# A change to a kernel

A Trainium2 kernel in raw Bass. Each change is traced through the code before it is run; then its result is given, and at the end why.

## The inputs

The reference program's inputs, by name, type and shape:

~~~text
x: float32 [3125, 256]
src: int32 [100000]
dst: int32 [100000]
node_type_24: int32 [3125]
L0_gnn_emb: float32 [24, 256]
L0_gnn_le_W1: float32 [1024, 512]
L0_gnn_le_b1: float32 [1024]
L0_gnn_ln_g: float32 [1024]
L0_gnn_ln_b: float32 [1024]
L0_gnn_le_W2: float32 [256, 1024]
L0_gnn_le_b2: float32 [256]
L0_gnn_W1: float32 [256, 256]
L0_gnn_al1: float32 [4, 64]
L0_gnn_ar1: float32 [4, 64]
L0_gnn_b1: float32 [256]
L0_gnn_W2: float32 [256, 256]
L0_gnn_al2: float32 [4, 64]
L0_gnn_ar2: float32 [4, 64]
L0_gnn_b2: float32 [256]
L0_ffn_gate_w: float32 [256, 8]
L0_ffn_gate_b: float32 [8]
L0_ffn_w1: float32 [8, 256, 1024]
L0_ffn_b1: float32 [8, 1024]
L0_ffn_w2: float32 [8, 1024, 256]
L0_ffn_b2: float32 [8, 256]
L1_gnn_W_w: float32 [256, 256]
L1_gnn_W_b: float32 [256]
L1_gnn_U_w: float32 [256, 256]
L1_gnn_U_b: float32 [256]
L1_gnn_V_w: float32 [256, 256]
L1_gnn_V_b: float32 [256]
L1_gnn_attn_l: float32 [256]
L1_gnn_attn_r: float32 [256]
L1_gnn_gamma: float32 [256]
L1_gnn_beta: float32 [256]
L1_ffn_W1: float32 [256, 1024]
L1_ffn_b1: float32 [1024]
L1_ffn_Wg: float32 [1024, 8]
L1_ffn_bg: float32 [8]
L1_ffn_Wd: float32 [8, 1024, 256]
L1_ffn_bd: float32 [8, 256]
~~~

## The kernel

This version passes the check below. Parts that the changes do not touch are left out, as marked.

~~~python
from contextlib import ExitStack
import numpy as np
import concourse.bass as bass
from concourse import mybir
F32 = mybir.dt.float32
BF16 = mybir.dt.bfloat16
I32 = mybir.dt.int32
U32 = mybir.dt.uint32
ALU = mybir.AluOpType
ACT = mybir.ActivationFunctionType
AX = mybir.AxisListType
ds = bass.ds
P = 128
N = 3125
D = 256
NB = -(-N // P)
# ... lines 17 to 20 left out
ET = 4
EG = ET * P
NG = (E + NB * (EG - 1)) // EG
UN = 4
NG = -(-NG // UN) * UN
GC = -(-NG // P)
H = 4
# ... lines 28 to 30 left out
F = 1024
FC = F // P
KC = D // P
NE = 8
CAP = max(1, -(-5 * N // (4 * NE)))
# ... lines 36 to 67 left out
QC = QR + QM
QB = -(-N // 32)
NG4 = NB * QC
RR = 4
RING = 12
QP = 32
ST = 3 * QP
# ... lines 75 to 109 left out
    def sb(name, shape, dt=F32):
        return ctx.enter_context(nc.sbuf_tensor(stage + name, shape, dt))
# ... lines 112 to 120 left out
    def sem(name):
        sems.append(nc.alloc_semaphore(stage + name))
        return sems[-1]
# ... lines 124 to 143 left out
        self.nc, self.C, self.A, self.p = nc, C, A, p
# ... lines 145 to 231 left out
        sb, ps, sem = alloc(nc, ctx, "sort_")
# ... lines 233 to 320 left out
        for kc in range(KC):
# ... lines 322 to 325 left out
def stage_encode_count(nc, C, A):
    with ExitStack() as ctx:
        sb, ps, sem = alloc(nc, ctx, "encode_")
        w1 = sb("w1", [P, KC, F]); w21 = sb("w21", [P, FC, D + 2 * H]); b21 = sb("b21", [P, D + 2 * H]); lab_w = sb("lab_w", [ST, F], BF16)
# ... lines 330 to 332 left out
        s_w = sem("s_w")
# ... lines 334 to 578 left out
        sb, ps, sem = alloc(nc, ctx, "mix_")
        one = sb("one", [P, 1])
        xn = [sb(f"xn{k}", [P, D]) for k in range(2)]
        oh = [sb(f"ohl{k}", [P, ST]) for k in range(2)]
        xT = [sb(f"xT{k}", [P, KC * P]) for k in range(2)]
# ... lines 584 to 833 left out
        sb, ps, sem = alloc(nc, ctx, f"scores{layer}_")
# ... lines 835 to 904 left out
        sb, ps, sem = alloc(nc, ctx, f"dense{layer}_")
# ... lines 906 to 1021 left out
def stage_attend(nc, C, A, table, layer):
    with ExitStack() as ctx:
        sb, ps, sem = alloc(nc, ctx, f"attend{layer}_")
# ... lines 1025 to 1027 left out
        oh = [sb(f"oh{k}", [P, ET, P]) for k in range(2)]
# ... lines 1029 to 1239 left out
def stage_between(nc, C, A):
    with ExitStack() as ctx:
        sb, ps, sem = alloc(nc, ctx, "between_")
# ... lines 1243 to 1248 left out
        s_w = sem("s_w"); s_wa = sem("s_wa"); s_wac = sem("s_wac"); s_den = sem("s_den"); s_h = sem("s_h")
# ... lines 1250 to 1252 left out
        with nc.Block(no_gpsimd_drain=True) as block:
# ... lines 1254 to 1288 left out
            def _(act):
                act.wait_ge(s_w, 64)
                for b in range(NB):
# ... lines 1292 to 1294 left out
                    for c in range(KC):
                        nc.scalar.activation(hT[b % 2][:, c * P:c * P + P], p_t[b % 2][:, c * P:c * P + P], ACT.Relu, bias=cols[:, c:c + 1]).then_inc(s_tc, 1)
            @block.tensor
            def _(pe):
                def turn(b):
                    pe.wait_ge(s_h, b + 1)
                    if b >= 2:
                        pe.wait_ge(s_tc, (b - 1) * KC)
# ... lines 1303 to 1310 left out
                for b in range(NB):
                    pe.wait_ge(s_tc, (b + 1) * KC)
# ... lines 1313 to 1319 left out
def stage_route(nc, C, A):
    with ExitStack() as ctx:
        sb, ps, sem = alloc(nc, ctx, "route_")
        bias = sb("bias2", [P, D]); den = sb("den2", [P, NB * H])
# ... lines 1324 to 1327 left out
        xT = [sb(f"xTr{k}", [P, KC * P]) for k in range(2)]
# ... lines 1329 to 1337 left out
        s_w = sem("s_w"); s_pl = sem("s_pl"); s_v = sem("s_v"); s_e1 = sem("s_e1"); s_e2 = sem("s_e2"); s_e3 = sem("s_e3")
        s_st = sem("s_st"); s_mv = sem("s_mv"); s_var = sem("s_var"); s_std = sem("s_std"); s_inv = sem("s_inv"); s_top = sem("s_top")
        s_xa = sem("s_xa"); s_t = sem("s_t"); s_tc = sem("s_tc"); s_l = sem("s_l"); s_lc = sem("s_lc"); s_one = sem("s_one"); s_cs = sem("s_cs")
        s_ex0 = sem("s_ex0"); s_ex1 = sem("s_ex1"); s_lane = sem("s_lane"); s_mark = sem("s_mark"); s_in = sem("s_in"); s_tab = sem("s_tab"); s_out = sem("s_out"); s_xad = sem("s_xad"); s_nil = sem("s_nil"); s_low = sem("s_low"); s_part = sem("s_part"); s_sum = sem("s_sum")
        s_fill = sem("s_fill"); s_next = sem("s_next")
        with nc.Block(no_gpsimd_drain=True) as block:
            @block.sync
            def _(sp):
                sp.dma_start(bias[:, :], A["b2"].partition_broadcast(P)).then_inc(s_w, 16)
# ... lines 1347 to 1356 left out
                for e in range(2):
                    sp.dma_start(C.ew2[e][:, :, :], A["ew2"][e * F:(e + 1) * F, :].rearrange("(c p) f -> p c f", p=P)).then_inc(s_next, 16)
                sp.dma_start(C.eb2[:, :], A["eb2"].rearrange("e d -> (e d)").partition_broadcast(P)).then_inc(s_next, 16)
                sp.dma_start(C.eb1[:, :, :], A["eb1"].rearrange("e (c p) -> p e c", p=P), allow_slow_non_contiguous=True).then_inc(s_next, 16)
# ... lines 1361 to 1366 left out
            def _(gp):
                nc.gpsimd.memset(C.edst[:, :], -1).then_inc(s_fill, 1)
                nc.gpsimd.memset(up[:, :], 1.0).then_inc(s_pl, 1)
                nc.gpsimd.iota(vali[:, :], pattern=[[P, NB]], base=0, channel_multiplier=1).then_inc(s_pl, 1)
# ... lines 1371 to 1379 left out
            def _(v):
# ... lines 1381 to 1390 left out
                nc.vector.memset(nil[:, :], 0.0).then_inc(s_nil, 1)
                nc.vector.tensor_scalar(hi[:, :], C.iota[:, 0:NB], float(-NB), None, ALU.add).then_inc(s_nil, 1)
# ... lines 1393 to 1398 left out
                def shifted(b):
                    v.wait_ge(s_e1, b + 1)
                    nc.vector.tensor_tensor(t1[b % 2][:, :], t1[b % 2][:, :], bias[:, :], ALU.add).then_inc(s_e2, 1)
# ... lines 1402 to 1437 left out
                v.wait_ge(s_l, NB)
# ... lines 1439 to 1441 left out
                nc.vector.tensor_reduce(top[:, :], lg[:, :, :], AX.X, ALU.max).then_inc(s_top, 1)
                nc.vector.tensor_scalar(ahead[:, :], C.iota[:, 0:NE], float(-NE), None, ALU.add).then_inc(s_top, 1)
# ... lines 1444 to 1449 left out
                nc.vector.tensor_reduce(ixf[:, :], cand[:, :, :], AX.X, ALU.min).then_inc(s_top, 1)
# ... lines 1451 to 1458 left out
                nc.vector.tensor_reduce(sm[:, :], ex[:, :, :], AX.X, ALU.add).then_inc(s_v, 1)
# ... lines 1460 to 1473 left out
                nc.vector.tensor_reduce(pos[:, :], pos3[:, :, :], AX.X, ALU.add).then_inc(s_v, 1)
# ... lines 1475 to 1491 left out
                nc.vector.tensor_tensor(intile[:, :, :], C.iota[:, 0:NX].unsqueeze(1).broadcast_to([P, NB, NX]),
# ... lines 1493 to 1508 left out
                for b in range(0, NB, 5):
                    nc.vector.tensor_tensor(inlane[:, b:b + 5, :], C.iota[:, 0:P].unsqueeze(1).broadcast_to([P, 5, P]),
# ... lines 1511 to 1524 left out
            def _(act):
                for b in range(NB + 1):
# ... lines 1527 to 1529 left out
                    if b >= 1:
                        act.wait_ge(s_t, b)
                        if b >= 3:
                            act.wait_ge(s_l, b - 2)
                        nc.scalar.copy(xT[(b - 1) % 2][:, :], p_t[(b - 1) % 2][:, 0:KC * P]).then_inc(s_tc, 1)
# ... lines 1535 to 1540 left out
            def _(pe):
                pe.wait_ge(s_w, 48)
                def turn(b):
                    pe.wait_ge(s_xa, b + 1)
                    if b >= 2:
                        pe.wait_ge(s_tc, b - 1)
                    for c in range(KC):
                        t = nc.tensor.transpose(p_t[b % 2][:, c * P:c * P + P], xa[:, b, c * P:c * P + P], C.ident[:, :])
                    t.then_inc(s_t, 1)
                turn(0)
                for b in range(NB):
                    if b + 1 < NB:
                        turn(b + 1)
                    pe.wait_ge(s_tc, b + 1)
                    for kc in range(KC):
                        t = nc.tensor.matmul(p_l[:, b * NE:b * NE + NE], xT[b % 2][:, kc * P:kc * P + P], gw[:, kc, :], start=(kc == 0), stop=(kc == KC - 1))
                    t.then_inc(s_l, 1)
# ... lines 1558 to 1564 left out
                for n in range(10):
                    nc.tensor.matmul(p_t[n % 2][:, :], nil[:, 0:P], nil[:, :], start=True, stop=True)
# ... lines 1567 to 1574 left out
def stage_experts(nc, C, A):
    with ExitStack() as ctx:
        sb, ps, sem = alloc(nc, ctx, "experts_")
        TS = TF + 1; wide = [P] * TF + [LEFT]
        w1, w2, b1, b2, dst = C.ew1, C.ew2, C.eb1, C.eb2, C.edst
        xi = C.exi
        xT = sb("xTe", [P, KC, CAP]); hT = sb("hTe", [P, FC, CAP])
# ... lines 1582 to 1585 left out
        s_t = sem("s_t"); s_tc = sem("s_tc"); s_h = sem("s_h"); s_hc = sem("s_hc")
# ... lines 1587 to 1594 left out
        lead = sb("elead", [P, QN]); first = sb("efirst", [P, QN]); jump = sb("ejump", [P, QN]); past = sb("epast", [P, QN]); full4 = sb("efull4", [P, NB])
        none = sb("enone", [P, NB]); where = sb("ewhere", [P, NB]); wherei = sb("ewherei", [P, NB + 1], I32)
        beyond = sb("ebeyond", [P, QN]); spilt = sb("espilt", [P, QN]); upper = sb("eupper", [P, QN]); spare = sb("espare", [P, 1]); whereg = sb("ewhereg", [P, 1])
# ... lines 1598 to 1603 stand in the diff
                          C.edges[ds(off, P * QR), :].rearrange("(p c) t -> p (c t)", c=QR)).then_inc(s_ix, 16)
        with nc.Block(no_gpsimd_drain=True) as block:
            @block.sync
            def _(sp):
                quarters = [0]
                def some_quarters(n):
                    for q in range(quarters[0], min(QN // 2, quarters[0] + n)):
# ... lines 1611 to 1616 stand in the diff
                        sp.wait_ge(s_h, (e + 1) * FC)
                        sp.dma_start(w1[k][:, :, :], A["ew1"][(e + 2) * D:(e + 3) * D, :].rearrange("(c p) f -> p c f", p=P)).then_inc(s_w1[k], 16)
                    if e == 0:
                        sp.wait_ge(s_edge0, 1)
                    some_quarters(9)
                    if e + 2 < NE:
                        sp.wait_ge(s_y, (e + 1) * TS)
                        sp.dma_start(w2[k][:, :, :], A["ew2"][(e + 2) * F:(e + 3) * F, :].rearrange("(c p) f -> p c f", p=P)).then_inc(s_w2[k], 16)
# ... lines 1625 to 1631 left out
            def _(gp):
                nc.gpsimd.iota(basei[:, :], pattern=[[P // H, QN]], base=0, channel_multiplier=0).then_inc(s_base, 1)
                nc.gpsimd.iota(sloti[:, :], pattern=[[0, 1]], base=0, channel_multiplier=1).then_inc(s_base, 1)
# ... lines 1635 to 1661 left out
                nc.gpsimd.tensor_copy(C.b3S[QP:QP + 1, :], b3[:, :]).then_inc(s_bs, 1)
                gp.wait_ge(s_bs, 5)
                nc.gpsimd.tensor_tensor(b3[:, :], b3[:, :], b3m[:, :], ALU.subtract).then_inc(s_bs, 1)
# ... lines 1665 to 1670 stand in the diff
                def boundaries():
                    nc.vector.tensor_scalar(qi[:, :], dst[:, :], QP.bit_length() - 1, None, ALU.arith_shift_right).then_inc(s_b, 1)
                    v.wait_ge(s_b, 1)
# ... lines 1674 to 1676 left out
                    nc.vector.tensor_scalar(relb[:, :], C.iota[:, 0:QN + 1], q0[:, 0:1], None, ALU.subtract).then_inc(s_b, 1)
# ... lines 1678 to 1698 left out
                def starts():
# ... lines 1700 to 1731 left out
                    nc.vector.tensor_reduce(where[:, :], by(past), AX.X, ALU.add).then_inc(s_m, 1)
# ... lines 1733 to 1752 left out
                    nc.vector.tensor_reduce(whereg[:, :], past[:, :], AX.X, ALU.add).then_inc(s_m, 1)
# ... lines 1754 to 1761 left out
                def shared(p, bias, share, out, w):
                    done, n = tiles[0] + 1, 6 * tiles[0]
                    tiles[0] += 1
                    nc.vector.tensor_tensor(y[0:w, :], p, bias, ALU.add).then_inc(s_yc, 1)
# ... lines 1766 to 1797 left out
            def _(act):
                for e in range(NE):
                    act.wait_ge(s_t, e + 1)
                    nc.scalar.copy(xT[:, :, :], p_t[:, :, 0:CAP]).then_inc(s_tc, 1)
                    for c in range(FC):
                        act.wait_ge(s_h, e * FC + c + 1)
                        nc.scalar.activation(hT[:, c, :], p_h[:, c % 2, 0:CAP], ACT.Relu, bias=b1[:, e, c:c + 1]).then_inc(s_hc, 1)
            @block.tensor
            def _(pe):
                def turn(e):
                    k = e % 2
                    pe.wait_ge(s_x[k], 16 * TS * (e // 2 + 1))
                    if e >= 1:
                        pe.wait_ge(s_tc, e)
# ... lines 1812 to 1816 left out
                def hidden(e):
                    k = e % 2
                    pe.wait_ge(s_tc, e + 1)
                    if e >= 2:
                        pe.wait_ge(s_w1[k], 16 * (e // 2))
                    for c in range(FC):
                        n = e * FC + c
                        if n >= 2:
                            pe.wait_ge(s_hc, n - 1)
                        for kc in range(KC):
                            m = nc.tensor.matmul(p_h[:, c % 2, 0:CAP], w1[k][:, kc, c * P:c * P + P], xT[:, kc, :], start=(kc == 0), stop=(kc == KC - 1))
                        m.then_inc(s_h, 1)
                        if n == FC - 2:
                            pe.wait_ge(s_q, 2)
                            pe.wait_ge(s_b, QK + 6)
                            nc.tensor.matmul(p_q[:, 0:QN + 2], onesq[:, :], below[:, :], start=True, stop=True).then_inc(s_tot, 1)
# ... lines 1833 to 1850 left out
def stage_gated_in(nc, C, A):
    with ExitStack() as ctx:
        sb, ps, sem = alloc(nc, ctx, "gated_in_")
# ... lines 1854 to 1857 left out
        row = [sb(f"rowg{k}", [P, 2 * D]) for k in range(2)]; us = [sb(f"us{k}", [P, D]) for k in range(2)]
# ... lines 1859 to 1863 left out
        s_w = sem("s_w"); s_yb = [sem(f"s_yb{k}") for k in range(4)]; s_y = sem("s_y"); s_ya = sem("s_ya"); s_st = sem("s_st"); s_var = sem("s_var"); s_std = sem("s_std")
        s_one = sem("s_one"); s_xn = sem("s_xn"); s_t = sem("s_t"); s_tc = sem("s_tc"); s_a = sem("s_a"); s_row = sem("s_row"); s_x = sem("s_x")
# ... lines 1866 to 1868 left out
        with nc.Block(no_gpsimd_drain=True) as block:
            @block.sync
            def _(sp):
# ... lines 1872 to 1878 left out
                def back(b, k):
                    sp.wait_ge(s_row, b * 3 + 1)
                    sp.wait_ge(s_pass, b * 2 + 2)
                    sp.dma_start(C.tab3[ds(b * P, P), :], row[k][:, :]).then_inc(s_rowd[k], 16)
# ... lines 1883 to 1917 left out
            def _(v):
# ... lines 1919 to 1940 left out
                def back(b, k):
# ... lines 1942 to 1944 left out
                    nc.vector.tensor_tensor(row[k][:, 0:D], p_a[k][:, 0, 0:D], al[:, :], ALU.mult).then_inc(s_row, 1)
# ... lines 1946 to 1964 left out
            def _(act):
# ... lines 1966 to 1973 left out
                def normal(b, k):
# ... lines 1975 to 1978 left out
                    nc.scalar.activation(xn[k][:, :], C.X[:, b * D:(b + 1) * D], ACT.Identity, bias=off[:, b:b + 1], scale=rstd[:, b:b + 1]).then_inc(s_xn, 1)
                def back(b, k):
# ... lines 1981 to 1983 left out
                    nc.scalar.copy(xT[k][:, :], p_t[k][:, 0:KC * P]).then_inc(s_tc, 1)
                def taken(b, k):
# ... lines 1986 to 1988 left out
                    nc.scalar.copy(row[k][:, D:2 * D], p_a[k][:, 1, D:2 * D]).then_inc(s_pass, 1)
# ... lines 1990 to 2003 left out
            def _(pe):
# ... lines 2005 to 2011 left out
                def turn(b, k):
                    pe.wait_ge(s_xn, b + 1)
                    if b >= 2:
                        pe.wait_ge(s_tc, b - 1)
                    for c in range(KC):
                        t = nc.tensor.transpose(p_t[k][:, c * P:c * P + P], xn[k][:, c * P:c * P + P], C.ident[:, :])
                    t.then_inc(s_t, 1)
                def products(b, k):
                    pe.wait_ge(s_tc, b + 1)
# ... lines 2021 to 2023 left out
                    for a, lo, w in ((0, 0, D), (1, D, 2 * D)):
                        for kc in range(KC):
                            nc.tensor.matmul(p_a[k][:, a, 0:w], xT[k][:, kc * P:kc * P + P], w3[:, kc, lo:lo + w], start=(kc == 0), stop=False)
# ... lines 2027 to 2033 left out
    return eng.If(eng.value_load(C.even[0:1, 0:1], min_val=0, max_val=1) == want)
def stage_strips(nc, C, A):
# ... lines 2036 to 2049 stand in the diff
        p_sg = [ps(f"p_sg{k}", [P, 2 * D]) for k in range(2)]; p_h = ps("p_h", [P, F])
        s_g = [sem(f"s_g{k}") for k in range(RING)]
        Gs = sb("Gs", [P, 1, 2 * D]); s_gs = sem("s_gs")
        s_row = [sem(f"s_row{k}") for k in range(RR)]; s_ip = sem("s_ip"); s_wr = [sem(f"s_wr{k}") for k in range(3)]; s_oT = sem("s_oT"); s_nil = sem("s_nil"); s_oh = sem("s_oh"); s_b = sem("s_b"); s_t = sem("s_t")
# ... lines 2054 to 2060 stand in the diff
        def rowed(b):
            return G[NE + 1][:, :, :].rearrange("p h d -> p (h d)")[:, 0:F] if b == NB - 2 else C.hrow[:, :]
        def hidden(b):
            return G[NE][:, :, :].rearrange("p h d -> p (h d)") if b == NB - 1 else HT
# ... lines 2065 to 2098 left out
        with nc.Block(no_gpsimd_drain=True) as block:
            @block.sync
            def _(sp):
                with when_even(C, sp, 1):
                    def load_row(g):
                        if g >= RR:
                            sp.wait_ge(s_oT, g - RR + 1)
                        sp.dma_start(row[g % RR][:, :, :].rearrange("p j e -> p (j e)"),
                                     C.dlr_d[g * H:(g + 1) * H, :].rearrange("j e -> (j e)").partition_broadcast(ST)).then_inc(s_row[g % RR], 16)
                    def load_wr(b):
                        for s in range(3):
                            sp.dma_start(wrs[b % 3][s * QP:(s + 1) * QP, :, :],
                                         C.wr_d[s, b * P:(b + 1) * P, :].rearrange("(j p) d -> p j d", p=QP)).then_inc(s_wr[b % 3], 16)
# ... lines 2112 to 2114 left out
                    for g in range(2, RR):
                        load_row(g)
                    load_wr(1)
                    sp.dma_start(gam[:, :], A["gamma"].partition_broadcast(P)).then_inc(s_w, 16)
                    sp.dma_start(bet[:, :], A["beta"].partition_broadcast(P)).then_inc(s_w, 16)
# ... lines 2120 to 2126 stand in the diff
                    load_u(1)
                    for g in range(RR, (NB + 3) * QC + 3):
                        if g < NG4:
# ... lines 2130 to 2138 left out
                        for e in range(NE):
                            if last_of(e) + 8 == g:
                                sp.wait_ge(s_use, last_of(e) + 1)
                                sp.dma_start(C.Wd[:, e * FC * D:(e + 1) * FC * D].rearrange("p (c d) -> p c d", d=D),
                                             A["fWd"][e * F:(e + 1) * F, :].rearrange("(c p) d -> p c d", p=P)).then_inc(s_Wd, 16)
                        b, i = divmod(g - 22, QC)
                        if i == 0 and 2 <= b < NB + 2:
                            n = b - 2
                            sp.wait_ge(s_q, 6 * n + 6)
                            sp.dma_start(C.hx_d[n * P:(n + 1) * P, F:F + D], C.X[:, n * D:(n + 1) * D]).then_inc(C.s_rows if n == NB - 1 else s_xd, 16)
                            sp.wait_ge(s_hr, 2 * n + 2)
                            sp.dma_start(C.hx_d[n * P:(n + 1) * P, 0:F], rowed(n)).then_inc(C.s_rows if n == NB - 1 else s_last2 if n == NB - 2 else s_hd, 16)
                    sp.wait_ge(s_xd, 16 * (NB - 1))
                    sp.wait_ge(s_hd, 16 * (NB - 2))
                    sp.wait_ge(s_last2, 16)
# ... lines 2154 to 2170 left out
            def _(v):
                with when_even(C, v, 1):
                    def masks(g):
                        b, i = divmod(g, QC)
                        v.wait_ge(s_row[g % RR], 16 * (g // RR + 1))
                        if g >= 2:
                            v.wait_ge(s_b, g - 1)
                        nc.vector.tensor_scalar(ohT[g % 2][:, :], row[g % RR][:, :, :].rearrange("p j e -> p (j e)"), ip[:, 0:1], None, ALU.is_equal).then_inc(s_oT, 1)
                        if g >= 4:
# ... lines 2180 to 2188 stand in the diff
                    v.wait_ge(s_ip, 4)
                    def add(g):
                        v.wait_ge(arrived(g), landed(g))
# ... lines 2192 to 2204 left out
                    def tail(b, i):
                        x = C.X[:, b * D:(b + 1) * D]
                        if i == 1:
# ... lines 2208 to 2216 left out
                            v.wait_ge(s_d, 4 * b + 3)
                            nc.vector.bn_aggr(mv[:, :], st[:, :]).then_inc(s_d, 1)
                            v.wait_ge(s_d, 4 * b + 4)
                            nc.vector.tensor_scalar(rstd[:, :], mv[:, 1:2], 1e-6, None, ALU.add).then_inc(s_var, 1)
                        if i == 3:
                            if b == 0:
                                v.wait_ge(s_w, 96)
                                v.wait_ge(s_wg, 2)
                                nc.vector.tensor_copy(wgp[:, :, 0:NE], wgt[:, :, :]).then_inc(s_wg, 1)
                            v.wait_ge(s_std, b + 1)
                            nc.vector.reciprocal(rstd[:, :], rstd[:, :]).then_inc(s_q, 1)
                            nc.vector.scalar_tensor_tensor(out=h, in0=h, scalar=mv[:, 0:1], in1=gam[:, :], op0=ALU.subtract, op1=ALU.mult).then_inc(s_q, 1)
                            v.wait_ge(s_q, 6 * b + 2)
# ... lines 2230 to 2240 left out
                        if i == QC + 3:
# ... lines 2242 to 2244 left out
                            if b >= 2:
                                v.wait_ge(s_t2, b - 1)
                            nc.vector.tensor_scalar(xn[b % 2][:, :], x, mv2[:, 0:1], rstd2[:, 0:1], ALU.subtract, ALU.mult).then_inc(s_xn, 1)
                        if i == 2 * QC + 3:
# ... lines 2249 to 2254 stand in the diff
                    nc.vector.tensor_reduce(sel[:, :], C.ident[:, :].rearrange("p (s e) -> p e s", e=QP)[:, 0:NE, :], AX.X, ALU.add).then_inc(s_wg, 1)
                    add(0)
                    each_step(group, tail)
            @block.scalar
            def _(act):
                with when_even(C, act, 1):
# ... lines 2261 to 2268 left out
                    def tail(b, i):
                        if i == 0:
# ... lines 2271 to 2273 left out
                            nc.scalar.copy(total[:, 0:D], p_sg[b % 2][:, 0:D]).then_inc(s_tot, 1)
                            nc.scalar.activation(total[:, D:2 * D], p_sg[b % 2][:, D:2 * D], ACT.Copy, bias=1e-6).then_inc(s_tot, 1)
# ... lines 2276 to 2281 left out
                        if i == QC + 4:
                            act.wait_ge(s_t2, b + 1)
                            if b >= 1:
# ... lines 2285 to 2298 stand in the diff
                                act.wait_ge(s_l, b)
                            nc.scalar.copy(LT[:, :], ffn(b)[:, 0:P]).then_inc(s_lt, 1)
                        if i == 2 * QC + 3:
# ... lines 2302 to 2304 left out
                            nc.scalar.copy(rowed(b)[:, 0:512], ffn(b)[:, 0:512]).then_inc(s_hr, 1)
                        if i == 2 * QC + 5:
                            act.wait_ge(s_tr, 2 * b + 2)
                            nc.scalar.copy(rowed(b)[:, 512:F], ffn(b)[:, 512:F]).then_inc(s_hr, 1)
                    each_step(group, tail)
            @block.tensor
            def _(pe):
                with when_even(C, pe, 1):
# ... lines 2313 to 2323 left out
                    def sums(g):
# ... lines 2325 to 2330 left out
                        for j in range(H):
                            t = nc.tensor.matmul(p_sg[b % 2][j * QP:(j + 1) * QP, :], oh[g % 4][:, j, :], sv[g % 2][:, j % wide(g), :],
                                                 start=(i == 0), stop=(i == QC - 1), tile_position=(0, j * QP))
                        t.then_inc(s_sg, 1)
                    def group(g):
                        if g + 2 < NG4:
                            expand(g + 2)
                        if g == 1:
# ... lines 2339 to 2345 stand in the diff
                            pe.wait_ge(s_xn, b + 1)
                            if b == NB - 1:
                                pe.wait_ge(s_use, NG4)
                            elif b >= 1:
                                pe.wait_ge(s_hr, 2 * b - 1)
                            for c in range(KC):
                                t = nc.tensor.transpose(ffn(b)[:, c * P:c * P + P], xn[b % 2][:, c * P:c * P + P], C.ident[:, :])
                            t.then_inc(s_t2, 1)
# ... lines 2354 to 2371 stand in the diff
                                    t = nc.tensor.matmul(ffn(b)[j * QP:(j + 1) * QP, 0:P], wgp[:, q, :], hidden(b)[:, q * P:q * P + P],
                                                         start=(a == 0), stop=(a == FC // H - 1), tile_position=(0, j * QP))
                            t.then_inc(s_l4, 1)
                        if i == 2 * QC + 2:
                            pe.wait_ge(s_lt, b + 1)
                            nc.tensor.matmul(ffn(b)[:, 512:512 + NE], LT[:, :], sel[:, :], start=True, stop=True).then_inc(s_l, 1)
                            for q in range(4):
                                t = nc.tensor.transpose(ffn(b)[:, q * P:q * P + P], hidden(b)[:, q * P:q * P + P], C.ident[:, :])
                            t.then_inc(s_tr, 1)
                        if i == 2 * QC + 4:
                            pe.wait_ge(s_lg, b + 1)
                            for q in range(4, FC):
                                t = nc.tensor.transpose(ffn(b)[:, q * P:q * P + P], hidden(b)[:, q * P:q * P + P], C.ident[:, :])
# ... lines 2385 to 2388 left out
def stage_gated(nc, C, A):
    with ExitStack() as ctx:
        sb, ps, sem = alloc(nc, ctx, "gated_")
        C.acc3 = C.Wd[:, 0:NB * 2 * D]; C.wr3 = sb("wr3", [P, NB * 3 * D], BF16)
        C.ix = sb("ixall", [P, NG * ET, 2], I32); C.dl = sb("dlall", [P, NG * ET])
# ... lines 2394 to 2396 left out
        oh = [sb(f"oh{k}", [P, ET, P]) for k in range(UN)]
# ... lines 2398 to 2401 left out
        p_sg = [ps(f"p_sg{k}", [P, 2 * D]) for k in range(2)]
# ... lines 2403 to 2405 left out
        tables = Tables(nc, C, A, sb, sem, p_sg[0], [G[k][:, :, :].rearrange("p c d -> p (c d)") for k in range(3)])
# ... lines 2407 to 2418 left out
        with nc.Block(no_gpsimd_drain=True) as block:
# ... lines 2420 to 2445 left out
            def _(v):
                with when_even(C, v, 0):
# ... lines 2448 to 2456 left out
                    def one_hot(g, k):
                        from_step(2, v, s_T, g, g - 1)
                        from_step(2, v, s_oh, g, g - 1)
                        nc.vector.tensor_tensor(ohb[k % 2][:, :, :], C.iota[:, :].unsqueeze(1).broadcast_to([P, ET, P]),
                                                C.dl[:, ds(g * ET, ET)].unsqueeze(2).broadcast_to([P, ET, P]), ALU.is_equal).then_inc(s_ohb, 1)
                    def accumulate(g, k, blk):
                        a = C.acc3[:, ds(blk * 2 * D, 2 * D)]
                        v.wait_ge(s_sg, g + 1)
                        nc.vector.tensor_tensor(a, a, p_sg[k % 2][:, :], ALU.add).then_inc(s_acc, 1)
# ... lines 2466 to 2482 left out
            def _(act):
                with when_even(C, act, 0):
                    def columns(g, k):
# ... lines 2486 to 2489 left out
                        nc.scalar.copy(oh[k][:, :, :], ohb[k % 2][:, :, :]).then_inc(s_oh, 1)
# ... lines 2491 to 2535 left out
def hidden_loops(nc, w1, b1, xT, HT, p_t, p_h, s_t, s_tc, s_h, s_hc, s_used):
    def matmuls(pe, b, k):
        pe.wait_ge(s_tc, b + 1)
        for a in range(2):
# ... lines 2540 to 2545 left out
            t.then_inc(s_h, 1)
    def copy_x(act, b, k):
        act.wait_ge(s_t, b + 1)
        from_step(2, act, s_h, b, b * 2 - 2)
        nc.scalar.copy(xT[k % 2][:, :], p_t[k % 2][:, 0:KC * P]).then_inc(s_tc, 1)
    def gelu(act, b, k):
        from_step(2, act, s_used, b, b - 1)
        for a in range(2):
            act.wait_ge(s_h, b * 2 + a + 1)
# ... lines 2555 to 2559 left out
def stage_gate(nc, C, A):
    with ExitStack() as ctx:
        sb, ps, sem = alloc(nc, ctx, "gate_")
# ... lines 2563 to 2566 left out
        s_w = sem("s_w"); s_u = [sem(f"s_u{k}") for k in range(4)]; s_r = sem("s_r"); s_ur = sem("s_ur"); s_q = sem("s_q")
# ... lines 2568 to 2571 left out
        xT = [sb(f"xT{k}", [P, KC * P]) for k in range(2)]
        HT = [sb(f"HT{k}", [P, FC * P]) for k in range(2)]
        w1 = sb("w1", [P, KC, F]); b1 = sb("b1", [P, FC]); wgt = sb("wg", [P, FC, NE]); bg = sb("bg", [P, NE])
        gam = sb("gam", [P, D]); bet = sb("bet", [P, D]); xf = sb("xf", [P, NB * D])
        p_t = [ps(f"p_t{k}", [P, 512]) for k in range(2)]; p_h = [ps(f"p_h{k}", [P, 2, 512]) for k in range(2)]; p_l = ps("p_l", [P, 512]); p_r = ps("p_r", [P, 512])
        hrow = sb("hrow", [P, F]); s_tr = sem("s_tr"); s_hr = sem("s_hr"); s_hd = sem("s_hd"); s_xd = sem("s_xd"); s_Wd = sem("s_Wd")
        s_xn = sem("s_xn"); s_t = sem("s_t"); s_tc = sem("s_tc"); s_h = sem("s_h"); s_hc = sem("s_hc"); s_l = sem("s_l"); s_lc = sem("s_lc")
        s_wd = sem("s_wd")
        matmuls, copy_x, gelu = hidden_loops(nc, w1, b1, xT, HT, p_t, p_h, s_t, s_tc, s_h, s_hc, s_l)
        with nc.Block(no_gpsimd_drain=True) as block:
            @block.sync
            def _(sp):
                with when_even(C, sp, 0):
# ... lines 2585 to 2591 left out
                    sp.dma_start(w1[:, :, :], A["fW1"].rearrange("(c p) f -> p c f", p=P)).then_inc(s_wd, 16)
                    sp.dma_start(b1[:, :], A["fb1"].rearrange("(c p) -> p c", p=P), allow_slow_non_contiguous=True).then_inc(s_wd, 16)
# ... lines 2594 to 2598 left out
                    for e in range(NE):
                        sp.dma_start(C.Wd[:, e * FC * D:(e + 1) * FC * D].rearrange("p (c d) -> p c d", d=D),
                                     A["fWd"][e * F:(e + 1) * F, :].rearrange("(c p) d -> p c d", p=P)).then_inc(s_Wd, 16)
# ... lines 2602 to 2604 left out
            def _(gp):
                with when_even(C, gp, 0):
                    for b in range(NB):
                        gp.wait_ge(s_hr, 2 * b + 2)
                        gp.dma_start(C.hx_d[b * P:(b + 1) * P, 0:F], hrow[:, :]).then_inc(s_hd, 16)
                    gp.wait_ge(s_q, NB * 5)
                    gp.dma_start(C.hx_d[:, F:F + D].rearrange("(b p) d -> p b d", p=P), C.X[:, :].rearrange("p (b d) -> p b d", d=D)).then_inc(s_xd, 16)
# ... lines 2612 to 2743 left out
def stage_dense(nc, C, A, out):
    with ExitStack() as ctx:
        sb, ps, sem = alloc(nc, ctx, "dense_")
# ... lines 2747 to 2749 left out
        nil = sb("nil", [P, 512], BF16); s_nil = sem("s_nil"); up = sb("up", [P, P]); upb = sb("upb", [P, P], BF16); onesq = sb("onesq", [P, P], BF16); vali = sb("vali", [P, NB], I32); val = sb("val", [P, NB]); hi = sb("hi", [P, NB], BF16); lo = sb("lo", [P, 1])
# ... lines 2751 to 2765 left out
        with nc.Block(no_gpsimd_drain=True) as block:
# ... lines 2767 to 2771 left out
            def _(gp):
                nc.gpsimd.memset(up[:, :], 1.0).then_inc(s_pl, 1)
                nc.gpsimd.iota(vali[:, :], pattern=[[P, NB]], base=0, channel_multiplier=1).then_inc(s_pl, 1)
# ... lines 2775 to 2796 left out
            def _(v):
                nc.vector.memset(nil[:, :], 0.0).then_inc(s_nil, 1)
# ... lines 2799 to 2802 left out
                nc.vector.tensor_scalar(hi[:, :], C.iota[:, 0:NB], float(-NB), None, ALU.add).then_inc(s_node, 1)
                nc.vector.tensor_reduce(top[:, :], lg[:, :, :], AX.X, ALU.max).then_inc(s_top, 1)
                nc.vector.tensor_scalar(ahead[:, :], C.iota[:, 0:NE], float(-NE), None, ALU.add).then_inc(s_top, 1)
# ... lines 2806 to 2811 left out
                nc.vector.tensor_reduce(ixf[:, :], cand[:, :, :], AX.X, ALU.min).then_inc(s_top, 1)
# ... lines 2813 to 2820 left out
                nc.vector.tensor_reduce(sm[:, :], ex[:, :, :], AX.X, ALU.add).then_inc(s_v, 1)
# ... lines 2822 to 2845 left out
                nc.vector.tensor_reduce(pastn[:, :], past[:, :, :], AX.X, ALU.add).then_inc(s_v, 1)
# ... lines 2847 to 2854 left out
                nc.vector.tensor_reduce(pos[:, :], pos3[:, :, :], AX.X, ALU.add).then_inc(s_v, 1)
# ... lines 2856 to 2895 left out
                def take(t):
# ... lines 2897 to 2905 left out
                    nc.vector.scalar_tensor_tensor(out=y[k][:, :], in0=y[k][:, :], scalar=share[:, t:t + 1], in1=hx[t % 4][:, F:F + D], op0=ALU.mult, op1=ALU.add).then_inc(s_fin, 1)
# ... lines 2907 to 2920 left out
            def _(act):
                act.wait_ge(s_nil, 1)
                for k in range(4):
# ... lines 2924 to 2926 left out
                    for c in range(0, F + D, 512):
                        nc.scalar.copy(hx[k][:, c:min(c + 512, F + D)], nil[:, 0:min(512, F + D - c)]).then_inc(s_room, 1)
# ... lines 2929 to 2938 left out
            def _(pe):
# ... lines 2940 to 2946 left out
                for n in range(24):
                    nc.tensor.matmul(p_y[n % 2][:, :], nil[:, 0:P], nil[:, :], start=True, stop=True)
# ... lines 2949 to 2959 left out
                def turn(t):
                    k = t % 2
                    pe.wait_ge(s_x[t % 4], 16 * (t // 4 + 1))
                    for a in range(2):
                        if t >= 2:
                            pe.wait_ge(s_hc, t * 2 - 3 + a)
                        for c in range(4):
                            q = a * 4 + c
                            m = nc.tensor.transpose(p_t[k][:, a, c * P:c * P + P], hx[t % 4][:, q * P:q * P + P], C.ident[:, :])
# ... lines 2969 to 2985 left out
def build(nc, A, out):
    C = Consts()
    C.edge_rows = P * EC + P * QC
    def dram(name, shape, dt=F32):
        return nc.dram_tensor(name, shape, dt, kind="Internal").ap()
    C.edges = dram("edges_d", (C.edge_rows, 2), I32)
    C.gtab_d = dram("gtab_d", (2, GC * P), I32)
    C.tab1 = dram("tab1_d", (NP, TW))
    C.tab2 = dram("tab2_d", (NP, TW))
    C.tab3 = dram("tab3_d", (NP, 2 * D))
    C.rise_d = dram("rise_d", (NB * H, P))
    C.u_d = dram("u_d", (NP, D))
    C.wr_d = dram("wr_d", (3, NP, D), BF16)
    C.hx_d = dram("hx_d", (NP, F + D))
    C.dlr_d = dram("dlr_d", (NB * QC * H, P), BF16)
    C.agg_d = dram("agg_d", (NP, 2 * D))
    C.xa_d = dram("xa_d", (NP, D))
    C.ffn_out = dram("ffn_out_d", (NE * CAP, D))
    with ExitStack() as ctx:
        sb, ps, sem = alloc(nc, ctx)
        C.X = sb("X", [P, NB * D])
        C.ident = sb("ident", [P, P]); C.bigi = sb("bigi", [P, P], BF16); C.identb = sb("identb", [P, P], BF16); C.iota = sb("iota", [P, P]); C.lab = sb("lab", [P, NB])
        C.gofs = sb("gofs", [1, GC * P], I32); C.gblk = sb("gblk_r", [1, GC * P], I32)
        C.gblkb = sb("gblkb", [P, GC * P], I32); C.gbase = sb("gbase", [P, GC * P])
        C.kept = sb("kept", [P, NB]); C.back = sb("back", [P, NB], I32)
        C.unsorted = sb("unsorted", [P, 1], I32); C.even = sb("even", [P, 1], I32)
        with ExitStack() as first:
# ... lines 3013 to 3037 left out
            bias = ExitStack()
            C.b3S = bias.enter_context(nc.sbuf_tensor("b3S", [ST, 3 * D], BF16, side="right"))
# ... lines 3040 to 3042 left out
            C.ew1 = [early(f"ew1_{k}", [P, KC, F]) for k in range(2)]; C.ew2 = [early(f"ew2_{k}", [P, FC, D]) for k in range(2)]
            C.eb1 = early("eb1", [P, NE, FC]); C.eb2 = early("eb2", [P, NE * D]); C.edst = early("edst", [P, EC], I32)
            C.exi = [early(f"exi{k}", [P, TF + 1, D]) for k in range(2)]; C.ewhere = early("ewhere", [P, NX], I32); C.eshare = early("eshare", [P, NX])
            stage_route(nc, C, A)
        sb, ps, sem = alloc(nc, ctx)
# ... lines 3048 to 3053 stand in the diff
            stage_gated_in(nc, C, A)
            bias.close()
            C.Wd = ctx.enter_context(nc.sbuf_tensor("Wd", [P, NE * FC * D], F32, side="right"))
# ... lines 3057 to 3060 left out
def laid_out(inputs):
# ... lines 3062 to 3068 left out
    return {
# ... lines 3070 to 3073 left out
        "b1": a["L0_gnn_b1"], "W2": a["L0_gnn_W2"], "W2T": a["L0_gnn_W2"].T, "alr2": heads(a["L0_gnn_al2"], a["L0_gnn_ar2"]), "b2": a["L0_gnn_b2"],
        "gate_w": a["L0_ffn_gate_w"], "gate_b": a["L0_ffn_gate_b"], "ew1": a["L0_ffn_w1"].reshape(NE * D, F), "eb1": a["L0_ffn_b1"],
        "ew2": a["L0_ffn_w2"].reshape(NE * F, D), "eb2": a["L0_ffn_b2"],
# ... lines 3077 to 3079 left out
        "fW1": a["L1_ffn_W1"], "fb1": a["L1_ffn_b1"], "fWg": a["L1_ffn_Wg"], "fbg": a["L1_ffn_bg"],
        "fWd": a["L1_ffn_Wd"].reshape(NE * F, D), "fbd": a["L1_ffn_bd"],
# ... lines 3082 to 3096 left out
~~~

## The check

Each version is built for the chip and then run in the instruction-level simulator with its race detector on. The run must end, and the outputs must be finite and agree with the reference within bounds. A version can fail by a data race, a semaphore race, a deadlock, NaN or inf, wrong values, a read of memory that it has not written, or a refusal by the build. The simulator fills memory that was never written with NaN and refuses most reads of bytes that still belong to an earlier tile. The race detector takes semaphore waits and drains, with what follows from them, as order. Queue order serves between TensorE's matmuls and transposes, except in the row-tile case below; on another engine it does not order a compute instruction's write after an earlier compute instruction's read, whatever the distance. It also counts as data races, when nothing orders them, two engines on one PSUM bank and 32-partition quadrant, reads included; two matmuls from different row tiles of one tiling mode into one bank and quadrant; and two Pool instructions in which different Q7 cores both read or both write the same 16 partitions, the cores being counted from each operand's start partition. A wait on an engine's compute instruction covers its earlier compute instructions. Most reads of SBUF or PSUM bytes last written under another tensor's name are refused, padding included.

## Change 1, to the kernel above

~~~diff
--- before.py
+++ after.py
@@ -1598,6 +1598,7 @@
         s_base = sem("s_base"); s_q = sem("s_q"); s_cnt = sem("s_cnt"); s_b = sem("s_b"); s_tot = sem("s_tot")
         s_edge0 = sem("s_edge0"); s_ix = sem("s_ix"); s_ixg = sem("s_ixg"); s_dl = sem("s_dl"); s_m = sem("s_m"); s_where = sem("s_where"); s_mixed = sem("s_mixed"); s_b3 = sem("s_b3"); s_bs = sem("s_bs")
         b3 = sb("b3", [1, 3 * D]); b3m = sb("b3m", [1, 3 * D], BF16)
+        b1r = sb("b1r", [1, F]); b1m = sb("b1m", [1, F], BF16); s_b1 = sem("s_b1"); s_b1s = sem("s_b1s")
         def load_quarter(eng, q, s_ix):
             off = eng.value_load(edge0i[0:1, q:q + 1], min_val=0, max_val=E)
             eng.dma_start(C.ixq[:, q, :, :].rearrange("p c t -> p (c t)"),
@@ -1611,6 +1612,7 @@
                         load_quarter(sp, q, s_ix)
                     quarters[0] = min(QN // 2, quarters[0] + n)
                 sp.dma_start(b3[:, :], A["b3"].rearrange("(a f) -> a f", a=1)).then_inc(s_b3, 16)
+                sp.dma_start(b1r[:, :], A["fb1"].rearrange("(a f) -> a f", a=1)).then_inc(s_b1, 16)
                 for e in range(NE):
                     k = e % 2
                     if e + 2 < NE:
@@ -1665,6 +1667,20 @@
                 gp.wait_ge(s_bs, 6)
                 nc.gpsimd.tensor_copy(C.b3S[2 * QP:2 * QP + 1, :], b3[:, :]).then_inc(s_bs, 1)
                 gp.wait_ge(s_bs, 7)
+                nc.gpsimd.memset(C.b1S[:, :], 0.0).then_inc(s_b1s, 1)
+                gp.wait_ge(s_b1, 16)
+                gp.wait_ge(s_b1s, 1)
+                nc.gpsimd.tensor_copy(C.b1S[0:1, :], b1r[:, :]).then_inc(s_b1s, 1)
+                gp.wait_ge(s_b1s, 2)
+                nc.gpsimd.tensor_tensor(b1r[:, :], b1r[:, :], C.b1S[0:1, :], ALU.subtract).then_inc(s_b1s, 1)
+                gp.wait_ge(s_b1s, 3)
+                nc.gpsimd.tensor_copy(b1m[:, :], b1r[:, :]).then_inc(s_b1s, 1)
+                nc.gpsimd.tensor_copy(C.b1S[QP:QP + 1, :], b1r[:, :]).then_inc(s_b1s, 1)
+                gp.wait_ge(s_b1s, 5)
+                nc.gpsimd.tensor_tensor(b1r[:, :], b1r[:, :], b1m[:, :], ALU.subtract).then_inc(s_b1s, 1)
+                gp.wait_ge(s_b1s, 6)
+                nc.gpsimd.tensor_copy(C.b1S[2 * QP:2 * QP + 1, :], b1r[:, :]).then_inc(s_b1s, 1)
+                gp.wait_ge(s_b1s, 7)
             @block.vector
             def _(v):
                 nc.vector.memset(onesq[:, :], 1.0).then_inc(s_q, 1)
@@ -2036,14 +2052,14 @@
     with ExitStack() as ctx:
         sb, ps, sem = alloc(nc, ctx, "strips_")
         G = [C.Wd[:, k * FC * D:(k + 1) * FC * D].rearrange("p (h d) -> p h d", h=H) for k in range(NE)] + [sb(f"G{k}", [P, H, 2 * D]) for k in range(NE, RING)]
-        row = [sb(f"row{k}", [ST, H, P], BF16) for k in range(RR)]; ipt = sb("ipt", [ST, P]); ip = sb("ip", [ST, 1])
-        oh = [sb(f"oh{k}", [P, H, QP]) for k in range(4)]; nil = sb("nil", [P, 2 * D], BF16)
+        row = [sb(f"row{k}", [ST, H, P], BF16) for k in range(RR)]; ip = sb("ip", [ST, 1])
+        oh = [sb(f"oh{k}", [P, H, QP]) for k in range(4)]; nil = sb("nil", [ST, P], BF16)
         ohT = [sb(f"ohT{k}", [ST, H * P], BF16) for k in range(2)]
         tv = [sb(f"tv{k}", [P, H, D]) for k in range(2)]; wrs = [sb(f"wrs{k}", [ST, H, D], BF16) for k in range(3)]
         sv = [sb(f"sv{k}", [P, H, 2 * D]) for k in range(2)]
         total = sb("total", [P, 2 * D]); h = total[:, 0:D]; den = total[:, D:2 * D]; U = [sb(f"U{k}", [P, D]) for k in range(2)]
         gam = sb("gam", [P, D]); bet = sb("bet", [P, D]); w1 = sb("w1", [P, KC, F]); wgt = sb("wg", [P, FC, NE]); bg = sb("bg", [P, NE])
-        b1 = sb("b1", [P, FC]); wgp = sb("wgp", [P, FC, QP]); sel = sb("sel", [P, NE]); LT = sb("LT", [P, P])
+        onesb = sb("onesb", [ST, P], BF16); wgp = sb("wgp", [P, FC, QP]); sel = sb("sel", [P, NE]); LT = sb("LT", [P, P]); ipt = LT[0:ST, :]
         st = sb("st", [P, 6]); mv = sb("mv", [P, 2]); rstd = sb("rstd", [P, 1]); st2 = sb("st2", [P, 6]); mv2 = sb("mv2", [P, 2]); rstd2 = sb("rstd2", [P, 1])
         xn = [sb(f"xn{k}", [P, D]) for k in range(2)]; xT = sb("xT", [P, KC * P]); HT = sb("HT", [P, F])
         p_b = ps("p_b", [P, H, D]); p_s = ps("p_s", [P, H, D])
@@ -2054,7 +2070,7 @@
         s_s = sem("s_s"); s_s2 = sem("s_s2"); s_use = sem("s_use"); s_sg = sem("s_sg"); s_tot = sem("s_tot")
         s_u = [sem(f"s_u{k}") for k in range(2)]; s_w = sem("s_w"); s_wg = sem("s_wg"); s_l4 = sem("s_l4"); s_lt = sem("s_lt"); s_d = sem("s_d"); s_ur = sem("s_ur"); s_var = sem("s_var"); s_std = sem("s_std")
         s_q = sem("s_q"); s_var2 = sem("s_var2"); s_std2 = sem("s_std2"); s_n = sem("s_n"); s_xn = sem("s_xn"); s_tr = sem("s_tr"); s_hr = sem("s_hr"); s_hd = sem("s_hd"); s_xd = sem("s_xd"); s_Wd = sem("s_Wd")
-        s_t2 = sem("s_t2"); s_tc = sem("s_tc"); s_h = sem("s_h"); s_he = sem("s_he"); s_l = sem("s_l"); s_lg = sem("s_lg"); s_last2 = sem("s_last2")
+        s_t2 = sem("s_t2"); s_tc = sem("s_tc"); s_h = sem("s_h"); s_he = sem("s_he"); s_l = sem("s_l"); s_lg = sem("s_lg"); s_last2 = sem("s_last2"); s_onesb = sem("s_onesb")
         BS = QR + 1
         def ffn(b):
             return p_s[:, :, :].rearrange("p h d -> p (h d)") if b == NB - 1 else p_h
@@ -2120,7 +2136,6 @@
                     sp.dma_start(w1[:, :, :], A["fW1"].rearrange("(c p) f -> p c f", p=P)).then_inc(s_w, 16)
                     sp.dma_start(wgt[:, :, :], A["fWg"].rearrange("(c p) e -> p c e", p=P)).then_inc(s_w, 16)
                     sp.dma_start(bg[:, :], A["fbg"].partition_broadcast(P)).then_inc(s_w, 16)
-                    sp.dma_start(b1[:, :], A["fb1"].rearrange("(c p) -> p c", p=P), allow_slow_non_contiguous=True).then_inc(s_w, 16)
                     def load_u(b):
                         sp.dma_start(U[b % 2][:, :], C.u_d[b * P:(b + 1) * P, :]).then_inc(s_u[b % 2], 16)
                     load_u(0)
@@ -2180,9 +2195,9 @@
                             v.wait_ge(s_sg, g - 3)
                         nc.vector.tensor_tensor(oh[g % 4][:, :, :], C.iota[:, 0:QP].unsqueeze(1).broadcast_to([P, H, QP]),
                                                 C.dlq[:, b * H:(b + 1) * H, i:i + 1].broadcast_to([P, H, QP]), ALU.is_equal).then_inc(s_oh, 1)
-                    nc.vector.tensor_tensor(ipt[:, :], C.ident[0:ST, :], C.iota[0:ST, :], ALU.mult).then_inc(s_ip, 1)
+                    nc.vector.tensor_tensor(ipt, C.ident[0:ST, :], C.iota[0:ST, :], ALU.mult).then_inc(s_ip, 1)
                     v.wait_ge(s_ip, 1)
-                    nc.vector.tensor_reduce(ip[:, :], ipt[:, :], AX.X, ALU.add).then_inc(s_ip, 1)
+                    nc.vector.tensor_reduce(ip[:, :], ipt, AX.X, ALU.add).then_inc(s_ip, 1)
                     v.wait_ge(s_ip, 2)
                     for s in range(1, 3):
                         nc.vector.tensor_scalar(ip[s * QP:(s + 1) * QP, :], ip[s * QP:(s + 1) * QP, :], float(-s * QP), None, ALU.add).then_inc(s_ip, 1)
@@ -2249,6 +2264,7 @@
                             v.wait_ge(s_l, b + 1)
                             nc.vector.tensor_tensor(C.lg[:, b, :], ffn(b)[:, 512:512 + NE], bg[:, :], ALU.add).then_inc(s_lg, 1)
                     nc.vector.memset(nil[:, :], 0.0).then_inc(s_nil, 1)
+                    nc.vector.memset(onesb[:, :], 1.0).then_inc(s_onesb, 1)
                     masks(0)
                     masks(1)
                     nc.vector.memset(wgp[:, :, :], 0.0).then_inc(s_wg, 1)
@@ -2285,14 +2301,11 @@
                                 act.wait_ge(s_h, FC * b)
                             nc.scalar.copy(xT[:, :], ffn(b)[:, 0:KC * P]).then_inc(s_tc, 1)
                         if i == QC + 9:
-                            if b == 0:
-                                act.wait_ge(s_w, 96)
-                            elif b < NB - 1:
+                            if 1 <= b < NB - 1:
                                 act.wait_ge(s_l4, b)
                                 act.wait_ge(s_tr, 2 * b)
                             act.wait_ge(s_h, FC * b + FC)
-                            for q in range(FC):
-                                nc.scalar.activation(hidden(b)[:, q * P:q * P + P], ffn(b)[:, q * P:q * P + P], ACT.Gelu, bias=b1[:, q:q + 1]).then_inc(s_he, 1)
+                            nc.scalar.activation(hidden(b)[:, 0:F], ffn(b)[:, 0:F], ACT.Gelu).then_inc(s_he, 1)
                         if i == 2 * QC + 1:
                             act.wait_ge(s_l4, b + 1)
                             if b >= 1:
@@ -2339,7 +2352,7 @@
                             pe.wait_ge(s_nil, 1)
                         if 1 <= g % QC < 5:
                             for n in range(4):
-                                nc.tensor.matmul(p_sg[g // QC % 2][:, :], nil[:, 0:P], nil[:, :], start=False, stop=False)
+                                nc.tensor.matmul(p_sg[g // QC % 2][:, :], nil[:, :], C.b1S[:, 0:2 * D], start=False, stop=False)
                         sums(g)
                     def tail(b, i):
                         if i == QC + 4:
@@ -2354,18 +2367,19 @@
                         if QC + 5 <= i < QC + 8:
                             if i == QC + 5:
                                 if b == 0:
-                                    pe.wait_ge(s_w, 96)
+                                    pe.wait_ge(s_w, 80)
+                                    pe.wait_ge(s_onesb, 1)
                                 pe.wait_ge(s_tc, b + 1)
                             if i == QC + 6 and 1 <= b < NB - 1:
                                 pe.wait_ge(s_hr, 2 * b)
                             for q in range(3 * (i - QC - 5), min(3 * (i - QC - 4), FC)):
                                 for kc in range(KC):
-                                    t = nc.tensor.matmul(ffn(b)[:, q * P:q * P + P], w1[:, kc, q * P:q * P + P], xT[:, kc * P:kc * P + P], start=(kc == 0), stop=(kc == KC - 1))
-                                t.then_inc(s_h, 1)
+                                    nc.tensor.matmul(ffn(b)[:, q * P:q * P + P], w1[:, kc, q * P:q * P + P], xT[:, kc * P:kc * P + P], start=(kc == 0), stop=False)
+                                nc.tensor.matmul(ffn(b)[:, q * P:q * P + P], C.b1S[:, q * P:q * P + P], onesb[:, :], start=False, stop=True).then_inc(s_h, 1)
                         if i == 2 * QC:
                             if b == 0:
                                 pe.wait_ge(s_wg, 3)
-                            pe.wait_ge(s_he, FC * b + FC)
+                            pe.wait_ge(s_he, b + 1)
                             for a in range(FC // H):
                                 for j in range(H):
                                     q = a * H + j
@@ -3048,6 +3062,7 @@
         C.lg = sb("lg", [P, NB, NE]); C.hrow = sb("hrow", [P, F]); C.s_rows = sem("s_rows")
         with ExitStack() as second:
             sb, ps, sem = alloc(nc, second)
+            C.b1S = sb("b1S", [ST, F], BF16)
             C.ixq = sb("ixq", [P, QN, QR, 2], I32); C.mixed = sb("mixed", [P, NB + 1, 2], I32); C.dlq = sb("dlq", [P, QN, QC])
             stage_experts(nc, C, A)
             ahead.close()
~~~

### Trace

1. The hunks, in order.
- `stage_experts`: new SBUF tensors `b1r` [1, F] fp32 and `b1m` [1, F] bf16, semaphores `s_b1`, `s_b1s`.
- SP queue: a DMA of `A["fb1"]` into `b1r`, +16 on `s_b1`.
- Pool queue: memset of `C.b1S`, then a three-part bf16 split of `b1r` into rows 0, 32, 64.
- `stage_strips`: `ipt` becomes `LT[0:ST, :]`; `nil` shrinks to [96, 128]; `b1` is replaced by `onesb` [96, 128] bf16.
- New semaphore `s_onesb`.
- The `b1` DMA on `s_w` is removed.
- Vector: `ipt` is used as a view; memset of `onesb`.
- ScalarE: `act.wait_ge(s_w, 96)` is removed; eight Gelus become one, with one `s_he` increment per block.
- TensorE filler matmul: operands `nil` and `C.b1S[:, 0:512]`.
- TensorE: `s_w` wait 96 becomes 80; a wait on `s_onesb`; a bias matmul closes each group; the `s_he` wait becomes `b + 1`.
- `build`: `C.b1S` [96, 1024] bf16 is allocated in `second`.

2. Pool chain on `s_b1s`. Memset gives 1. The copy into row 0 waits `s_b1` 16 and `s_b1s` 1, and gives 2. The subtract waits 2 and gives 3. The two copies follow the wait for 3 and give 4 and 5. The second subtract waits 5 and gives 6; the last copy waits 6 and gives 7; `gp.wait_ge(s_b1s, 7)` ends it. Every read of `b1r`, `b1m` and row 0 follows a wait on its writer.

3. The two copies without a wait between them. Both read `b1r` from partition 0; one writes `b1m` at partition 0, the other `C.b1S[32:33]`. Cores count from each operand's start partition, and each operand has one partition, so core 0 does both reads. The writes land on partitions 0 and 32, different groups of 16. No pair of different cores meets on one group. Both subtracts have their two inputs starting at partition 0 (`b1r` with `C.b1S[0:1]`, then with `b1m`), which is why `b1m` exists. The preceding `gp.wait_ge(s_bs, 7)` separates the memset from the `b3` chain.

4. Who writes `C.b1S` before TensorE reads it? The memset covers all 96 × 1024 elements under that name, in the Block of `stage_experts`, and the Pool queue waits for its own last write. The readers sit in a later Block. The code that ends a Block is not printed. `second` is still open at `stage_gated_in` (line 3054 follows the hunk at the same indent); the call of `stage_strips` is left out.

5. `ipt` inside `LT`. Vector writes `LT[0:96]` (`s_ip` 1), waits, reduces it (`s_ip` 2), waits 2. ScalarE first writes `LT` at `nc.scalar.copy(LT[:, :], ffn(0)[:, 0:P])` behind `act.wait_ge(s_l4, 1)`. `s_l4` comes from matmuls behind `pe.wait_ge(s_wg, 3)`, and the vector increments of `s_wg` come after `v.wait_ge(s_ip, 2)`. The write after read is ordered. The name is the same tensor's, and the copy overwrites all 128 rows before `matmul(..., LT, sel)`.

6. Filler matmul. `lhsT` = `nil` [96, 128] bf16, `rhs` = `C.b1S[:, 0:512]` [96, 512] bf16, output [128, 512] fp32, one bank. K is 96 on both sides. Zeros times finite values add zero. `pe.wait_ge(s_nil, 1)` stays ahead of it. Its operands start at partition 0, like those of `sums`, so it is not another row tile. Other uses of `nil` in the omitted lines of this stage are not visible.

7. Bias matmul. `lhsT` = `C.b1S[:, q*128:(q+1)*128]` [96, 128], `rhs` = `onesb` [96, 128]: out[m, n] is the sum of rows 0, 32, 64 at column q·128+m, the bias of feature m on partition m. The old bias `b1[p, q]` = `fb1[q*128 + p]` matches. For each q: kc = 0 with start, kc = 1, then the bias with `start=False`. The Trainium skill, "PSUM — Partial Sum Buffer", says a start clears the written-bits of the whole bank but not the data. Group q is complete before group q+1 starts, so its sums survive, and the bias matmul adds where kc = 0 set the bits. The group mixes fp32 and bf16 matmuls; each instruction has one dtype on both operands and writes fp32. `onesb` is read behind `pe.wait_ge(s_onesb, 1)`.

8. `s_h` and `s_he`. `s_h` still rises 8 per block, now on the last matmul of each group; ScalarE waits 8, ..., 104 at b = 12, 200 at b = 24. `s_he` rises 1 per block; TensorE waits 1, 13, 25. The Gelu reads 1024 fp32 over two banks, with every column written by q = 0..7. For b = 24, `ffn` is `p_s` flattened (4·256 = 1024) and `hidden` is `G[8]` flattened (2048), sliced to 1024. The waits on `s_l4` and `s_tr` for 1 ≤ b < 24 are kept. The removed ScalarE wait guarded only `b1`.

9. `s_w`, the increments. The printed DMAs of the SP queue before the change: `gam`, `bet` (2118, 2119), `w1`, `wgt`, `bg`, `b1` (2120 to 2123). Six times 16 is 96, exactly the constant of all three waits in the passing code. After the change five remain: 16, 32, 48, 64, 80.

10. Could an omitted line add a further 16? Lines 2112 to 2114 and 2130 to 2138 are left out. The count of step 9 already accounts for the full 96, and the change itself lowers the TensorE wait to 80, which treats 80 as the new total. Nothing printed supplies a sixth increment. `s_w` is allocated per stage, so `stage_gate` has another semaphore.

11. `s_w`, the waits. TensorE: 80, met. ScalarE: removed. Vector: in `tail`, `if i == 3: if b == 0: v.wait_ge(s_w, 96)` at line 2223. The vector hunks cover 2180 to 2188 and 2249 to 2254; line 2223 lies between them and is unchanged. With `s_w` at 80, the Vector queue stops at b = 0, i = 3.

12. What follows. Vector never gives the third `s_wg`, `s_q` or `s_xn`. TensorE stops at the latest at `pe.wait_ge(s_xn, 1)`, ScalarE at `act.wait_ge(s_t2, 1)`, SP at `sp.wait_ge(s_q, 6)` or earlier on `s_oT`. No engine can raise `s_w`.

13. Is the wait reached? It lies under `when_even(C, v, 1)`, which runs when `C.even` is 1. The lines that compute `C.even` are left out. With `C.even` 0 the stage is skipped and the stale wait never executes.

14. Space. `C.b1S` adds 2 KiB per partition; `b1r` and `b1m` add 6 KiB in `stage_experts`; `stage_strips` drops 512 bytes (`ipt`) and 768 (`nil`), gains 256 less 32. The totals cannot be formed from the printed lines.

15. Weighing. The Pool chain, the alias and the new matmuls close on printed waits and shapes. The one fault is `v.wait_ge(s_w, 96)` against a total of 80, certain on every schedule once the `even == 1` branch runs. A refusal for space would come earlier but has no printed support. The forecast is a hang at the Vector tail of block 0, with a small chance of a pass if the branch is skipped.

Verdict before the run: it deadlocks (chance of passing: 6 in 100).

### Result

The version deadlocked.

~~~text
DeadlockException: Deadlock detected!
simulate(): machine quiescent with 5 timeline(s) still parked — deadlock:
  The program has branches, so an instruction said to be still to come may never run.
  Core 0: DVE is stuck at I-30434 (EventSemaphore, just before kernel.py:2240): strips_s_w (Sem152) is 80 and must be >= 96. Everything found on this core that adds to it has run; SP I-26814 (DMACopy, kernel.py:2138) is the last in program order.
  Core 0: PL is stuck at I-27880 (RegisterMove, just before kernel.py:2180): strips_s_use (Sem147) is 14 and must be >= 15. DVE I-30460 (TensorTensor, kernel.py:2219) would add 1, but comes 15 instructions after I-30434, where DVE is stuck; 235 more instructions would add to it.
  Core 0: ACT is stuck at I-34180 (EventSemaphore, just before kernel.py:2281): strips_s_t (Sem144) is 15 and must be >= 16. DVE I-30452 (TensorTensor, kernel.py:2210) would add 1, but comes 10 instructions after I-30434, where DVE is stuck; 234 more instructions would add to it.
  Core 0: PE is stuck at I-36154 (EventSemaphore, just before kernel.py:2334): strips_s_oT (Sem140) is 16 and must be >= 17. DVE I-30455 (TensorScalarPtr, kernel.py:2193) would add 1, but comes 12 instructions after I-30434, where DVE is stuck; 233 more instructions would add to it.
  Core 0: SP is stuck at I-26859 (DMACopy, kernel.py:2122): strips_s_oT (Sem140) is 16 and must be >= 17. DVE I-30455 (TensorScalarPtr, kernel.py:2193) would add 1, but comes 12 instructions after I-30434, where DVE is stuck; 233 more instructions would add to it.
~~~

## Trying a fix

Steps 9 and 11 found this fault: `strips_s_w` is 80 where DVE must see 96, and everything that adds to it has run. The Vector wait at b = 0, i = 3 is the only stale one printed; lowering it to 80 counts all five remaining loads.

~~~diff
--- before.py
+++ after.py
@@ -2236,5 +2236,5 @@
                         if i == 3:
                             if b == 0:
-                                v.wait_ge(s_w, 96)
+                                v.wait_ge(s_w, 80)
                                 v.wait_ge(s_wg, 2)
                                 nc.vector.tensor_copy(wgp[:, :, 0:NE], wgt[:, :, :]).then_inc(s_wg, 1)
~~~

Five DMAs of 16 reach 80, so Vector passes the wait with `gam`, `bet`, `wgt` and `bg` all landed, and the other four queues resume behind it. No space or increment count changes. The risk is a fault the hang hid: the bias matmuls in `p_h`, the single Gelu over two banks and the new `s_he` counts have not run yet. Their printed waits and shapes close, so a pass is likely. Chance of passing: 89 in 100.

The patched version passed the check.

The run confirms that 80 is reachable and that the rest of the change, now executed past the hang, satisfies the check; the patched version was not run on a chip. The patch cures the fault: the wait still covers all five loads. It gives up no overlap and no part of the change. No run tested the bias matmuls, the single Gelu or the `C.b1S` split alone, so none is proven by itself.

## Why change 1 failed

The rule comes from the code and the message: a wait above the sum of all increments never passes. In the passing kernel the sixth DMA, the load of `b1`, met the Vector wait. A chip that takes the `when_even(C, v, 1)` branch would hang too (not run); the Trainium skill, "Debugging Trainium Hangs", names unsatisfiable semaphore waits as a cause of hangs.

The trace in hindsight. Step 11 decided it, on the count of step 9; both hold.

The message settles three doubts: step 10 (no left-out DMA adds to `s_w`), step 13 (the `even == 1` branch runs) and step 14 (the build found space). Step 12 gave latest stops and, for SP, the earlier stop on `s_oT`, which is where SP stopped. PE stopped earlier on `s_oT` and ACT on `s_t`; the step left out PL, stuck on `s_use`.

Steps 4 and 6 rested on left-out lines (the Block end, the call of `stage_strips`, other uses of `nil`); the patched version keeps that code, so the check accepts it. The trace named no second fault, and the run of the patched version showed none.

To carry over. When a change removes a DMA from a semaphore that several loads share, recount the total and find every wait on that semaphore on every engine of the stage, including those in lines the diff does not touch.
